# Pass 1 of the edge aggregation: the one-hot row pick for odd groups is moved one pair ahead, with a prologue and a spare pair at the end

A Trainium2 kernel in raw Bass, reviewed for correctness before it was run.

## The reference

~~~python
import numpy as np
import jax
import jax.numpy as jnp
def _softmax(x, axis=-1):
    return jax.nn.softmax(x, axis=axis)
def _gelu(x):
    return jax.nn.gelu(x, approximate=True)
def _silu(x):
    return jax.nn.silu(x)
def _sigmoid(x):
    return jax.nn.sigmoid(x)
def _layernorm(x, axis=-1, eps=1e-05):
    m = jnp.mean(x, axis=axis, keepdims=True)
    v = jnp.var(x, axis=axis, keepdims=True)
    return (x - m) / jnp.sqrt(v + eps)
def _scatter_add(tgt, idx, src, axis=0):
    return tgt.at[idx].add(src)
def _segment_sum(src, seg, n):
    return jax.ops.segment_sum(src, seg, n)
kernel_name = 'mk_gnn_resnorm_d2_gnn_r8_1fa59f'
def setup_inputs(seed: int=0):
    np.random.seed(seed)
    _w = jnp.asarray
    def _rec_inputs():
        import jax
        import jax.numpy as jnp
        _gk = jax.random.key(seed)
        x = -0.000202 + 1 * jax.random.normal(jax.random.fold_in(_gk, 1), (6250, 128), jnp.float32)
        src = jax.random.randint(jax.random.fold_in(_gk, 2), (100000,), 0, 6250, jnp.int32)
        dst = jax.random.randint(jax.random.fold_in(_gk, 3), (100000,), 0, 6250, jnp.int32)
        _o = jnp.argsort(dst, stable=True)
        src = src[_o]
        dst = dst[_o]
        edge_attr_128 = -8.16379e-05 + 0.999858 * jax.random.normal(jax.random.fold_in(_gk, 12), (100000, 128), jnp.float32)
        edge_weight = jax.random.uniform(jax.random.fold_in(_gk, 14), (100000,), jnp.float32, 0.0, 0.999998)
        return (x, src, dst, edge_attr_128, edge_weight)
    x, src, dst, edge_attr_128, edge_weight = _rec_inputs()
    def _L0_gnn_setup():
        import jax, jax.numpy as jnp
        import numpy as np
        N = 6250
        E = 75000
        D_IN = 128
        D_HID = 128
        def gcn_conv(x, src, dst, ew, W, b):
            n = x.shape[0]
            deg = jax.ops.segment_sum(ew, dst, num_segments=n)
            dinv = jnp.where(deg > 0, jax.lax.rsqrt(deg), 0.0)
            norm = dinv[src] * ew * dinv[dst]
            h = x @ W
            msg = h[src] * norm[:, None]
            out = jax.ops.segment_sum(msg, dst, num_segments=n)
            return out + b
        key = jax.random.key(seed)
        k1, k2, k3, k4, k5, k6, k7 = jax.random.split(key, 7)
        x = jax.random.normal(k1, (N, D_IN), dtype=jnp.float32)
        edge_index = jax.random.randint(k2, (2, E), 0, N, dtype=jnp.int64)
        edge_weight = jax.random.uniform(k3, (E,), dtype=jnp.float32)
        s1 = 1.0 / np.sqrt(D_IN)
        s2 = 1.0 / np.sqrt(D_HID)
        W1 = jax.random.uniform(k4, (D_IN, D_HID), dtype=jnp.float32, minval=-s1, maxval=s1)
        b1 = jax.random.uniform(k5, (D_HID,), dtype=jnp.float32, minval=-s1, maxval=s1)
        W2 = jax.random.uniform(k6, (D_HID, D_IN), dtype=jnp.float32, minval=-s2, maxval=s2)
        b2 = jax.random.uniform(k7, (D_IN,), dtype=jnp.float32, minval=-s2, maxval=s2)
        return {'x': x, 'edge_index': edge_index, 'edge_weight': edge_weight, 'W1': W1, 'b1': b1, 'W2': W2, 'b2': b2}
    _L0_gnn_all = _L0_gnn_setup()
    _L0_gnn_in = {k: v for k, v in _L0_gnn_all.items() if k in ('W1', 'b1', 'W2', 'b2')}
    del _L0_gnn_all
    def _L1_gnn_setup():
        import jax, jax.numpy as jnp
        import numpy as np
        NEG_SLOPE = 0.01
        key = jax.random.key(seed)
        ks = jax.random.split(key, 8)
        N, E, D = (6250, 100000, 128)
        return {'h': jax.random.normal(ks[0], (N, D), jnp.float32), 'r_h': jax.random.normal(ks[1], (E, D), jnp.float32), 'fc_w': jax.random.normal(ks[2], (D, D), jnp.float32) * 0.05, 'fc_r_w': jax.random.normal(ks[3], (D, D), jnp.float32) * 0.05, 'attn_w': jax.random.normal(ks[4], (1, 3 * D), jnp.float32) * 0.05, 'loop_w': jax.random.normal(ks[5], (D, D), jnp.float32) * 0.05, 'src': jax.random.randint(ks[6], (E,), 0, N, jnp.int32), 'dst': jax.random.randint(ks[7], (E,), 0, N, jnp.int32)}
    _L1_gnn_all = _L1_gnn_setup()
    _L1_gnn_in = {k: v for k, v in _L1_gnn_all.items() if k in ('fc_w', 'fc_r_w', 'attn_w', 'loop_w')}
    del _L1_gnn_all
    return {'x': x, 'src': src, 'dst': dst, 'edge_attr_128': edge_attr_128, 'edge_weight': edge_weight, 'L0_gnn_W1': _L0_gnn_in['W1'], 'L0_gnn_b1': _L0_gnn_in['b1'], 'L0_gnn_W2': _L0_gnn_in['W2'], 'L0_gnn_b2': _L0_gnn_in['b2'], 'L1_gnn_fc_w': _L1_gnn_in['fc_w'], 'L1_gnn_fc_r_w': _L1_gnn_in['fc_r_w'], 'L1_gnn_attn_w': _L1_gnn_in['attn_w'], 'L1_gnn_loop_w': _L1_gnn_in['loop_w']}
def reference(x, src, dst, edge_attr_128, edge_weight, L0_gnn_W1, L0_gnn_b1, L0_gnn_W2, L0_gnn_b2, L1_gnn_fc_w, L1_gnn_fc_r_w, L1_gnn_attn_w, L1_gnn_loop_w):
    import jax
    import jax.numpy as jnp
    def _L0_gnn_ref(x, edge_index, edge_weight, W1, b1, W2, b2):
        import jax, jax.numpy as jnp
        import numpy as np
        N = 6250
        E = 75000
        D_IN = 128
        D_HID = 128
        def gcn_conv(x, src, dst, ew, W, b):
            n = x.shape[0]
            deg = jax.ops.segment_sum(ew, dst, num_segments=n)
            dinv = jnp.where(deg > 0, jax.lax.rsqrt(deg), 0.0)
            norm = dinv[src] * ew * dinv[dst]
            h = x @ W
            msg = h[src] * norm[:, None]
            out = jax.ops.segment_sum(msg, dst, num_segments=n)
            return out + b
        n = x.shape[0]
        loops = jnp.arange(n, dtype=edge_index.dtype)
        src = jnp.concatenate([edge_index[0], loops])
        dst = jnp.concatenate([edge_index[1], loops])
        ew = jnp.concatenate([edge_weight, jnp.ones((n,), dtype=edge_weight.dtype)])
        h = gcn_conv(x, src, dst, ew, W1, b1)
        h = jax.nn.relu(h)
        h = gcn_conv(h, src, dst, ew, W2, b2)
        return jax.nn.sigmoid(h)
    def _L1_gnn_ref(h, r_h, fc_w, fc_r_w, attn_w, loop_w, src, dst):
        import jax, jax.numpy as jnp
        import numpy as np
        NEG_SLOPE = 0.01
        N, D = h.shape
        z = h @ fc_w.T
        rh = r_h @ fc_r_w.T
        zs = z[src]
        zd = z[dst]
        aw = attn_w.reshape(3, D)
        e = zs @ aw[0] + zd @ aw[1] + rh @ aw[2]
        e = jnp.where(e >= 0, e, NEG_SLOPE * e)
        m = jax.ops.segment_max(e, dst, num_segments=N)
        ex = jnp.exp(e - m[dst])
        den = jax.ops.segment_sum(ex, dst, num_segments=N)
        alpha = ex / den[dst]
        msg = alpha[:, None] * (zs + rh)
        agg = jax.ops.segment_sum(msg, dst, num_segments=N)
        out = jax.nn.relu(agg + z @ loop_w)
        return out
    edge_index = jnp.stack([src, dst])
    x = _layernorm(x + _L0_gnn_ref(x, edge_index, edge_weight, L0_gnn_W1, L0_gnn_b1, L0_gnn_W2, L0_gnn_b2), axis=-1)
    x = _layernorm(x + _L1_gnn_ref(x, edge_attr_128, L1_gnn_fc_w, L1_gnn_fc_r_w, L1_gnn_attn_w, L1_gnn_loop_w, src, dst), axis=-1)
    return x
_drawn_inputs = setup_inputs
def setup_inputs(seed=0):
    import zlib
    import numpy as np
    out = dict(_drawn_inputs(seed))
    spreads = {}
    factors = {'edge_weight': 8.0,
     'L0_gnn_W1': 8.0,
     'L0_gnn_b1': 8.0,
     'L0_gnn_W2': 4.435,
     'L0_gnn_b2': 3.865}
    for name, (base, spread) in spreads.items():
        noise = np.random.default_rng([zlib.crc32(name.encode()), seed]).standard_normal(out[name].shape)
        drawn = base * np.exp(spread * noise) if base else spread * noise
        out[name] = jnp.asarray(drawn.astype(out[name].dtype))
    for name, factor in factors.items():
        out[name] = (out[name] * factor).astype(out[name].dtype)
    return out
~~~

## The kernel before

This version passed the check below.

Parts that the change does not touch are left out, as marked.

~~~python
import concourse.bass as bass
from concourse import mybir
from contextlib import ExitStack
FP32 = mybir.dt.float32
BF16 = mybir.dt.bfloat16
I32 = mybir.dt.int32
ALU = mybir.AluOpType
ACT = mybir.ActivationFunctionType
AX = mybir.AxisListType
DVE, PE = mybir.EngineType.DVE, mybir.EngineType.PE
N, E, D = 6250, 100000, 128
P = 128
W = 128
GT = 8
GE = GT * P
G = -(-E // GE)
T = G * GT
EB = -(-T // P)
TP = EB * P
HG = G // 2
UG = 14
IT = G // UG
RG = 7
RTN = G // RG
RT = RG * GT
BACK = (0, 1, 2, 0, 1, 2, 3)
NBACK = max(BACK) + 1
RHS = (0, 1, 2, 3, 4) * 2 + (0, 1, 2, 3)
NRH = max(RHS) + 1
RS = RG + NBACK + NRH - 2
CREDIT = 16
NB = -(-N // P)
NC = 7
NCH = NB // NC
ACT_OH = 2
NV = 4
FB = 3 * NC
OUTB = (0, 1, 4, 5, 6, 7)
IDS = (0, 1, 0, 1, 0, 1, 0)
CB = 7
NP = NB // CB
DP = 4
AP = NP - DP
NLAST = N - (NB - 1) * P
NA = NB * P + W
FT = E // P
REST = FT - (EB - 1) * P
FR = E - FT * P
LP, LW = 125, 800
FAR = float(1 << 20)
BIG = 1.0e30
EPS = 1.0e-5
SLOPE = 0.01
assert G * GE == T * P and IT * UG == G and 2 * RG == UG and HG == RG * IT and TP - T >= RT and NCH * NC == NB and LP * LW == E
def build(nc, x, src, dst, edge_attr, edge_weight, W1, b1, W2, b2, fc_w, fc_r_w, attn_w, loop_w, out):
    ctx = ExitStack()
    with ctx:
        def sb(name, shape, dt=FP32):
            return ctx.enter_context(nc.sbuf_tensor(name, shape, dt))
        def sem(name):
            return ctx.enter_context(nc.semaphore(name))
        def scratch(name, shape, dt=FP32):
            return nc.dram_tensor(name, shape, dt).ap()
# ... lines 64 to 120 left out
        S = sb("S", [P, 2, GT, W])
        SH = S[:, :, :, :].bitcast(BF16)
# ... lines 123 to 162 left out
        ps = [ctx.enter_context(nc.psum_tensor(f"ps{k}", [P, 512], FP32)) for k in range(8)]
# ... lines 164 to 184 left out
        block = ctx.enter_context(nc.Block())
        def summed_by(p, n):
            return CREDIT + p * G + n
        def group(p, it, j):
            if p == 1:
                return it * UG + j, j % RG
            pair, fresh = divmod(j, 2)
            return it * RG + (pair + HG * fresh), pair if fresh else RG + BACK[pair % RG]
        def from_pool(p, q, k):
            return not (p == 1 and k == 0 and q % 2)
        def landed(p, slot, turns):
            return sum(16 for pp in range(p + 1) for t in range(turns if pp == p else RTN) for k in range(GT)
                       if from_pool(pp, t * RG + slot, k))
        def last_use(seq, j):
            return next(d for d in range(1, len(seq) + 1) if seq[(j - d) % len(seq)] == seq[j])
        def out_bank(r):
# ... lines 201 to 208 left out
        def ecols(q, n=GT):
            return bass.ds(q * GT, n)
        def erows(ap, first, n):
            return ap[first * P:(first + n) * P].rearrange("(t p) -> t p", p=P)
        @block.sync
        def _(sp):
# ... lines 215 to 246 left out
            sp.dma_start(rank_d.rearrange("(b t p) -> t b p", t=P, p=P), loH[:, :, :]).then_inc(s("lo_stored"), 16)
            def store_chunks(table, made, stored, rows=rows):
                with sp.Fori(0, NCH) as c:
                    for m, n in made:
                        sp.wait_ge(m, c * n + n)
                    sp.dma_start(table[bass.ds(c * NC * P, NC * P), :].rearrange("(b p) d -> p b d", p=P),
                                 rows[:, bass.ds(c * NC, NC), :]).then_inc(stored, 16)
            def park(r):
                with sp.Fori(0, RG) as t:
                    for j in range(RG):
                        sp.wait_ge(gathered[j], t * (16 * GT) + landed(2 * r, j, 1))
                        sp.dma_start(parked_d[bass.ds(t * RG + j, 1), :, :].rearrange("a p n -> (a p) n"),
                                     ring[:, j, :, :]).then_inc(parked[j], 16)
                for j in range(RG):
                    sp.wait_ge(parked[j], 16 * RG * (r + 1))
            def reload(p, t, j):
                sp.wait_ge(s("summed"), t * UG + (summed_by(p, 1) + 2 * (j - last_use(BACK, j))))
                sp.dma_start(ring[:, RG + BACK[j], :, :], parked_d[bass.ds(t * RG + j, 1), :, :].rearrange("a p n -> (a p) n")
                             ).then_inc(reloaded[BACK[j]], 16)
            park(0)
            with sp.Fori(0, IT) as t:
                for j in range(RG):
                    reload(0, t, j)
            def rh_rows(q, n=GT):
                return edge_attr[bass.ds(q * GE, n * P), :].rearrange("(t p) d -> p t d", p=P)
            def load_last_rh(tile, loaded, tails):
                sp.dma_start(tile[0:FR, FT - (G - 1) * GT, :], edge_attr[FT * P:E, :]).then_inc(s("tail_loaded"), 16)
                sp.wait_ge(s("tail_loaded"), 16 * tails)
                sp.dma_start(tile[:, 0:FT - (G - 1) * GT, :], rh_rows(G - 1, FT - (G - 1) * GT)).then_inc(loaded, 16)
            store_chunks(h1_d, [(s("h1_made"), NC)], s("h1_stored"))
            for j in range(2):
                sp.wait_ge(lo_loaded[j], 16 * (G // 2 + 1))
            def load_pair1(t, j, last=False):
                sp.wait_ge(s("ids_used"), t * RG + (j + 3 - last_use(IDS, j)))
                sp.dma_start(ids[:, IDS[j], :], src[bass.ds((t * UG + (2 * j + 1)) * GE, P)].rearrange("(a e) -> a e", a=1)
                             .broadcast_to([P, P])).then_inc(ids_loaded[IDS[j]], 16)
                for h in range(2):
                    n = 2 * j + h
                    sp.wait_ge(s("rh_dotted"), t * UG + (n + 1))
                    if last and h:
                        load_last_rh(rh[:, 1], rh_loaded[1], 1)
                    else:
                        sp.dma_start(rh[:, h], rh_rows(t * UG + n)).then_inc(rh_loaded[h], 16)
            with sp.Fori(0, IT - 1) as t:
                for j in range(RG):
                    load_pair1(t, j)
            for j in range(RG):
                load_pair1(IT - 1, j, j == RG - 1)
            store_chunks(x2_d, X2_MADE, s("x2_stored"), xsb)
            park(1)
            sp.wait_ge(s("selected"), 2 * G + 1)
            for j in range(2):
                sp.wait_ge(lo_loaded[j], 16 * (G + 2))
                sp.wait_ge(rank_loaded[j], 16 * (G // 2 + 1))
            def load_pair(t, j, last=False):
                reload(2, t, j)
                for h in range(2):
                    n = 2 * j + h
                    q, _ = group(2, t, n)
                    sp.wait_ge(s("summed"), t * UG + (summed_by(2, 1) + n - last_use(RHS, n)))
                    if last and h:
                        load_last_rh(rhv[RHS[n]], rh2_loaded[RHS[n]], 2)
                    else:
                        sp.dma_start(rhv[RHS[n]], rh_rows(q)).then_inc(rh2_loaded[RHS[n]], 16)
            with sp.Fori(0, IT - 1) as t:
# ... lines 312 to 315 left out
            with any_wide(sp):
                sp.wait_ge(s("summed"), summed_by(2, G))
                with sp.Fori(0, G - 1) as g:
                    sp.wait_ge(s("wide_group"), g + (3 * G + 1))
# ... lines 320 to 322 left out
            with sp.Fori(0, NCH - 1) as c:
                sp.wait_ge(s("out_made"), c + 2)
                sp.dma_start(out[bass.ds(c * NC * P, NC * P), :].rearrange("(b p) d -> p b d", p=P),
                             xsb[:, bass.ds(c * NC, NC), :]).then_inc(s("out_stored"), 16)
            sp.wait_ge(s("out_made"), NCH + 1)
            sp.dma_start(out[(NCH - 1) * NC * P:(NB - 1) * P, :].rearrange("(b p) d -> p b d", p=P),
# ... lines 329 to 332 left out
        def _(pool):
# ... lines 334 to 346 left out
            def turn(p, table, t, half, free, before):
                pool.wait_ge(s("staged"), t + (p * RTN + 1))
                for j in range(RG):
# ... lines 350 to 358 left out
                    if j == RG // 2:
# ... lines 360 to 362 left out
                        pool.sem_inc(s("pool_passed"))
                        nc.gpsimd.tensor_copy(stage[:, 1 - half, :], srcC[:, bass.ds(t * RT + RT, RT)]).then_inc(s("staged"), 1)
            def parked_pass(p, table):
                r = p // 2
                turn(p, table, 0, 0, lambda j: None, p and (lambda m: landed(p, m, 0)))
                with pool.Fori(0, RG // 2) as i:
                    for h in range(2):
                        turn(p, table, i * 2 + (1 + h), 1 - h, lambda j: pool.wait_ge(parked[j], i * 32 + 16 * (r * RG + 1 + h)),
                             lambda m: i * (2 * 16 * GT) + landed(p, m, 1 + h))
                turn(p, table, RG, 1, lambda j: pool.wait_ge(parked[j], 16 * RG * (r + 1)), lambda m: landed(p, m, RG))
                with pool.Fori(0, RG // 2) as i:
                    for h in range(2):
                        turn(p, table, i * 2 + (RG + 1 + h), h,
                             lambda j: pool.wait_ge(s("summed"), i * (2 * UG) + (summed_by(p, 2 * j + 2) + h * UG)),
                             lambda m: i * (2 * 16 * GT) + landed(p, m, RG + 1 + h))
            def wide_gathers(p, table):
                pool.wait_ge(s("summed"), summed_by(p, G))
                with any_wide(pool):
                    with pool.Fori(0, G) as g:
# ... lines 382 to 395 left out
            with pool.Fori(0, RTN // 2) as i:
                for h in range(2):
                    turn(1, h1_d, i * 2 + h, h, lambda j: pool.wait_ge(s("summed"), i * UG + (summed_by(1, j + 1) + (h - 1) * RG)),
                         lambda m: i * (landed(1, m, 2) - landed(1, m, 0)) + landed(1, m, h))
            wide_gathers(1, h1_d)
# ... lines 401 to 407 left out
        def _(pe):
            nbatch = 0
            pe.wait_ge(s("ident_made"), 1)
            def rows_to_cols(tile, ready, count):
                nonlocal nbatch
                pe.wait_ge(ready, count)
                for h in range(2):
                    if nbatch >= 2:
# ... lines 416 to 475 left out
            for c in range(NCH):
                pe.wait_ge(s("x1_made"), c + 1)
                for b in range(NC):
                    if b % 4 == 0:
                        pe.wait_ge(s("x1_evac"), c * 2 + (b // 4 + 1))
                    last = nc.tensor.transpose(ps[b // 4][:, (b % 4) * P:(b % 4 + 1) * P],
                                               rows[:, c * NC + b, :], ident[:, :])
                    if b in (3, NC - 1):
                        last.then_inc(s("x1_turned"), 1)
            def lookups(r):
                with pe.Fori(0, G // 2) as i:
                    for j in range(2):
                        pe.wait_ge(s("onehot_built"), i * 2 + (j + 1 + r * (G + 1)))
                        for k in range(GT):
                            for part in range(3):
                                last = nc.tensor.matmul(ps[4 + j][:, 64 * k:64 * k + NB], ohL[:, j, k * P:(k + 1) * P], tab[:, part, :],
                                                        start=(part == 0), stop=(part == 2))
                        for k in range(GT if r else 0):
                            for part in range(3):
                                last = nc.tensor.matmul(ps[2 + j][:, k:k + 1], ohR[:, j, k * P:(k + 1) * P],
                                                        s1w[:, part, bass.ds(i * 2 + j, 1)], start=(part == 0), stop=(part == 2))
                        last.then_inc(s("looked_up"), 1)
            pe.sem_inc(s("summed"), CREDIT)
            pe.wait_ge(s("tables_split"), 1)
            lookups(0)
            def slot_loads(loaded, seq, it, j, before=0):
                uses = seq.count(seq[j])
                pe.wait_ge(loaded[seq[j]], it * (16 * uses) + 16 * (before * uses + seq[:j + 1].count(seq[j])))
            def sum_pass(p):
                with pe.Fori(0, IT) as it:
                    for j in range(UG):
                        _, slot = group(p, 0, j)
                        if p == 1:
                            pe.wait_ge(gathered[slot], it * (landed(1, slot, 2) - landed(1, slot, 0)) + landed(1, slot, j // RG + 1))
                        elif j % 2:
                            pe.wait_ge(gathered[slot], it * (16 * GT) + landed(p, slot, RG + 1))
                        else:
                            slot_loads(reloaded, BACK, it, j // 2, p // 2 * IT)
                        pe.wait_ge(s("S_built"), it * UG + (p * (G + 1) + j + 1))
                        if p == 1 and j % 2:
                            pe.wait_ge(s("assisted"), it * RG + (j // 2 + 1))
                        for k in range(GT):
                            last = nc.tensor.matmul(ps[2 + j % 2][:, 0:W], ring[:, slot, k, :], S[:, j % 2, k, :],
                                                    start=(k == 0), stop=(k == GT - 1))
                        if p == 2:
                            slot_loads(rh2_loaded, RHS, it, j)
                            for k in range(GT):
                                last = nc.tensor.matmul(ps[2 + j % 2][:, W:2 * W], rhv[RHS[j]][:, k, :], S[:, j % 2, k, :],
                                                        start=(k == 0), stop=(k == GT - 1))
                        last.then_inc(s("summed"), 1)
                        if p == 1 and j % 2 == 0:
                            m = j // 2
                            for c in range(NP):
                                if c < DP:
                                    pe.wait_ge(s("oh_built"), it * (RG * DP) + (m * DP + c + 2))
                                    piece = ohV[:, c % 2]
                                else:
                                    pe.wait_ge(s("oh_built_act"), it * (RG * AP) + (AP + m * AP + c - DP + 1))
                                    piece = ohA[:, (c - DP) % 2]
                                for b in range(CB):
                                    last = nc.tensor.matmul(ps[6][:, 0:D], piece[:, b, :], rows[:, c * CB + b, :],
                                                            start=(c + b == 0), stop=(c == NP - 1 and b == CB - 1))
                                last.then_inc(s("oh_used"), 1)
            pe.sem_inc(s("oh_used"), NP)
            sum_pass(0)
            with any_wide(pe):
                wide_sums(1, (0, P, lambda k: ring[:, 0, k, :]))
            def layer(weight, ready, count, made, evac, turned, free, prod, rows=rows):
                pe.wait_ge(ready, count)
                for b in range(NB):
                    pe.wait_ge(free, b + 1)
                    nc.tensor.matmul(ps[4 + b % NC % 4][:, 0:D], acc[:, 0, b * P:(b + 1) * P], weight[:, :],
                                     start=True, stop=True).then_inc(prod, 1)
                for c in range(NCH):
                    for m, n in made:
                        pe.wait_ge(m, (c + 1) * n)
                    for b in range(NC):
                        if b % 4 == 0:
                            pe.wait_ge(evac, c * 2 + (b // 4 + 1))
                        last = nc.tensor.transpose(ps[b // 4][:, (b % 4) * P:(b % 4 + 1) * P],
                                                   rows[:, c * NC + b, :], ident[:, :])
                        if b in (3, NC - 1):
                            last.then_inc(turned, 1)
            layer(w1, s("sums_made"), 1, [(s("h1_made"), NC)], s("h1_evac"), s("h1_turned"), s("l1_free"), s("l1_prod"))
            sum_pass(1)
            with any_wide(pe):
                wide_sums(2, (0, P, lambda k: ring[:, 0, k, :]))
            layer(w2, s("sums_made"), 2, X2_MADE,
                  s("x2_evac"), s("x2_turned"), s("l2_free"), s("l2_prod"), xsb)
            pe.wait_ge(s("x2_evac"), 2 * NCH + 2)
            for b in range(NB):
                last = nc.tensor.matmul(ps[6][:, 2 * b:2 * b + 2], x2T[:, b * P:(b + 1) * P], v01[:, :], start=True, stop=True)
            last.then_inc(s("scores"), 1)
            pe.wait_ge(s("tables_split"), 2)
            for part in range(3):
                last = nc.tensor.transpose(ps[1][0:NB, part * 64:(part + 1) * 64].bitcast(BF16), s1p[:, part, :], ident_h[:, :])
            last.then_inc(s("s1_turned"), 1)
            pe.wait_ge(s("s1_loaded"), 16)
            with pe.Fori(0, IT) as it:
                first = bases(PE, it * UG, UG)
                for j in range(UG):
                    last = nc.tensor.matmul(ps[7][:, bass.ds(it * UG + j, 1)], s1P[:, bass.ds(first[j], W)], ones_h[:, :],
                                            start=True, stop=True)
                last.then_inc(s("windows"), 1)
            pe.wait_ge(s("tables_split"), 4)
            lookups(1)
            with any_wide(pe):
                with pe.Fori(0, NB) as r:
                    pe.wait_ge(s("wide_s1_used"), r + 1)
                    nc.tensor.matmul(ps[2][:, 0:P], S[:, 1, 0, :], x2T[:, bass.ds(r * P, P)], start=True, stop=True
                                     ).then_inc(s("wide_s1"), 1)
            pe.wait_ge(s("e_cols"), 1)
# ... lines 588 to 618 left out
        def _(act):
            act.wait_ge(s("flag_made"), 1)
            act.wait_ge(s("ew_split"), 1)
            with act.Fori(0, IT) as it:
                for j in range(UG):
# ... lines 624 to 632 left out
                    act.sem_inc(s("act_passed"))
                    nc.scalar.activation(SH[:, j % 2, GT - ACT_OH:GT, 0:W], far[:, j % 2, :, :], ACT.Relu, scale=-1.0, bias=1.0
                                         ).then_inc(s("deg_onehot_act"), 1)
            act.wait_ge(s("deg_made"), 1)
# ... lines 637 to 640 left out
            nc.scalar.activation(dtmp[:, 0, :], dtmp[:, 0, :], ACT.Sqrt).then_inc(s("deg_root"), 1)
            def evacuate(turned, count, evac, dest, col0, ready=None):
                with act.Fori(0, NCH) as c:
                    for h in range(2):
                        n = 4 if h == 0 else NC - 4
                        act.wait_ge(turned, c * 2 + (h + 1 + count))
                        act.sem_inc(s("act_passed"))
                        nc.scalar.copy(dest[:, bass.ds(c * (NC * P) + h * 4 * P, n * P)], ps[h][:, 0:n * P]
                                       ).then_inc(evac, 1)
            evacuate(s("x1_turned"), 0, s("x1_evac"), acc[:, 0, :], 0)
            def load_lo(r):
                def one(q, j):
                    for dram, tile, loaded in ((lo_d, loB, lo_loaded[j]), (rank_d, rankB, rank_loaded[j]))[:1 + r]:
                        act.dma_start(tile[:, j, :], dram[bass.ds(q * GE, GE)].rearrange("(a n) -> a n", a=1)
                                      .broadcast_to([P, GE])).then_inc(loaded, 16)
                for j in range(2):
                    one(j, j)
                with act.Fori(1, G // 2 + 1) as i:
                    for j in range(2):
                        act.wait_ge(s("onehot_built"), i * 2 + (j - 1 + r * (G + 1)))
                        one(i * 2 + j, j)
            act.wait_ge(s("lo_stored"), 32)
            load_lo(0)
            for b in range(NB):
                act.wait_ge(s("l1_free"), b + 4)
                last = nc.scalar.activation(rows[:, b, :], u[:, b % NC, :], ACT.Relu, scale=dinv[:, b:b + 1])
                last.then_inc(s("h1_made"), 1)
            evacuate(s("h1_turned"), 0, s("h1_evac"), acc[:, 0, :], 0)
            act.sem_inc(s("oh_built_act"), AP)
            act.wait_ge(s("blk0_made"), 1)
            with act.Fori(0, IT) as it:
                for m in range(RG):
                    act.wait_ge(s("ids_used"), it * RG + (m + 3))
                    for a in range(AP):
                        c = DP + a
                        act.wait_ge(s("oh_used"), it * (RG * NP) + (NP + m * NP + (c - 1 if a > 1 else 0 if a == 0 else c - NP + 1)))
                        act.wait_ge(s("oh_built_act"), it * (RG * AP) + (AP + m * AP + a))
                        act.sem_inc(s("act_passed"))
                        for b in range(CB):
                            last = nc.scalar.activation(farA[:, b, :], away, ACT.Abs, bias=nblk0[:, c * CB + b:c * CB + b + 1])
                        last.then_inc(s("far_made"), 1)
                        act.wait_ge(s("far_made"), it * (RG * AP) + (m * AP + a + 1))
                        act.sem_inc(s("act_passed"))
                        nc.scalar.activation(ohA[:, a % 2, :, :], farA[:, :, :], ACT.Relu, scale=-1.0, bias=1.0
                                             ).then_inc(s("oh_built_act"), 1)
                    _, slot = group(1, 0, 2 * m + 1)
                    act.wait_ge(s("oh_used"), it * (RG * NP) + (m + 2) * NP)
                    act.wait_ge(s("summed"), it * UG + (summed_by(1, 2 * m + 2) - RG))
                    act.sem_inc(s("act_passed"))
                    nc.scalar.copy(ring[:, slot, 0, :], ps[6][:, 0:D]).then_inc(s("assisted"), 1)
            for b in range(NB):
                act.wait_ge(s("l2_free"), b + 4)
                nc.scalar.activation(pre1[:, b, :], pre1[:, b, :], ACT.Sigmoid).then_inc(s("l2_sigm"), 1)
            act.wait_ge(s("stats_made"), 1)
            nc.scalar.activation(sd[:, :], mv[:, :, 1], ACT.Sqrt, bias=epsc[:, 0:1]).then_inc(s("std_made"), 1)
            act.wait_ge(s("scale_made"), 1)
            for c in range(NCH):
                for b in range(c * NC + NV, (c + 1) * NC):
                    last = nc.scalar.activation(xsb[:, b, :], pre1[:, b, :], ACT.Identity, scale=rs[:, b:b + 1], bias=nmr[:, b:b + 1])
                last.then_inc(s("x2_made_act"), 1)
            evacuate(s("x2_turned"), 0, s("x2_evac"), x2T[:, :], 0)
            act.wait_ge(s("s1_rows"), 1)
            act.dma_start(s1_d[:, :].rearrange("k (a p) -> a k p", p=P), s1rows[:, :, :]).then_inc(s("s1_stored"), 16)
            act.wait_ge(s("s1_stored"), 16)
            act.wait_ge(s("s1_cleared"), 1)
# ... lines 706 to 721 left out
            for c in range(NCH):
                blks = slice(c * NC, (c + 1) * NC)
                act.wait_ge(s("stats_made"), c + 2)
                nc.scalar.activation(sd[:, blks], mv[:, blks, 1], ACT.Sqrt, bias=epsc[:, 0:1]).then_inc(s("std_made"), 1)
                act.wait_ge(s("scale_made"), c + 2)
                for b in range(c * NC, (c + 1) * NC):
# ... lines 728 to 730 left out
        def _(dve):
# ... lines 732 to 741 left out
            v.tensor_scalar(ident_h[:, :], iota[:, :], pidx[:, 0:1], None, ALU.is_equal)
            v.tensor_scalar(ident[:, :], iota[:, :], pidx[:, 0:1], None, ALU.is_equal).then_inc(s("ident_made"), 1)
            dve.wait_ge(s("src_loaded"), 16 * (EB + 1))
            v.tensor_copy(rowF[:, 1], srcR).then_inc(s("rowF_made"), 1)
            v.tensor_scalar(loI, srcR, P - 1, None, ALU.bitwise_and).then_inc(s("lo_split"), 1)
            ncol = [0]
            def cols_from(dest):
# ... lines 749 to 800 left out
            dve.wait_ge(s("awT_copied"), 1)
            v.tensor_copy(a2B[:, :], awT[:, 2:3].broadcast_to([P, P])).then_inc(s("awT_copied"), 1)
            dve.wait_ge(s("wprod"), 2)
            v.tensor_copy(v01[:, :], ps[4][:, 0:2])
# ... lines 805 to 814 left out
            def wide_sums(ph, w, target, psum):
# ... lines 816 to 819 left out
                with dve.Fori(0, G) as g:
# ... lines 821 to 826 left out
                    with dve.Fori(0, NB) as r:
# ... lines 828 to 832 left out
                        v.tensor_tensor(win, psum, win, ALU.add)
                        v.tensor_scalar(dst_e, dst_e, float(P), None, ALU.subtract).then_inc(s("wide_added"), 1)
                        dve.wait_ge(s("wide_added"), g * NB + r + (n + 2))
            def deg_onehot(q, slot):
                for k in range(GT - ACT_OH):
                    last = v.tensor_scalar(SH[:, slot, k, 0:W], iota_h[:, :], rankC[:, bass.ds(q * GT + k, 1)], None, ALU.is_equal)
# ... lines 839 to 854 left out
            link(v.tensor_scalar(dinv[:, :], ps[7][:, 0:NB], 1.0, None, ALU.add))
            v.tensor_scalar(dtmp[:, 0, :], dinv[:, :], 1e-30, None, ALU.max).then_inc(s("deg_clamped"), 1)
            link(v.tensor_scalar(dtmp[:, 1, :], dinv[:, :], 0.0, None, ALU.is_gt))
            dve.wait_ge(s("deg_root"), 1)
# ... lines 859 to 900 left out
            link(v.tensor_tensor(t2C[:, 0:T], t2C[:, 0:T], ewC[:, 0:T], ALU.mult))
            def build_S(q, slot, wcols, between=None):
                for k in range(GT):
                    col = bass.ds(q * GT + k, 1)
# ... lines 905 to 908 left out
            def edge_pass(p, wcols):
                naccs = 2 if p == 2 else 1
                build_S(0, 0, wcols)
                with dve.Fori(0, IT) as it:
                    if p == 1:
                        first = bases(DVE, it * UG, UG)
                    else:
                        halves = bases(DVE, it * RG, RG), bases(DVE, it * RG + HG, RG)
                        first = [halves[j % 2][j // 2] for j in range(UG)]
                    for j in range(UG):
                        q, _ = group(p, it, j)
                        if p == 1:
                            pass1_step(q, it, j)
                        else:
                            build_S(group(p, it, j + 1)[0], (j + 1) % 2, wcols)
                        win = acc[:, 0:naccs, bass.ds(first[j], W)]
                        dve.wait_ge(s("acc_added"), it * UG + (p * (G + 1) + j + 1))
                        dve.wait_ge(s("summed"), it * UG + summed_by(p, j + 1))
                        v.tensor_tensor(win, ps[2 + j % 2][:, 0:naccs * W].rearrange("p (a w) -> p a w", a=naccs), win, ALU.add
                                        ).then_inc(s("acc_added"), 1)
            dve.sem_inc(s("acc_added"), 1)
            edge_pass(0, t2C)
            dve.wait_ge(s("acc_added"), G + 1)
            with any_wide(dve):
                wide_sums(1, t2C, lambda r: acc[:, 0:1, bass.ds(r * P, P)],
                          ps[2][:, 0:W].rearrange("p (a w) -> p a w", w=W))
            dve.sem_inc(s("sums_made"), 1)
            dve.sem_inc(s("l1_free"), 3)
            dve.sem_inc(s("h1_evac"), 2)
            for b in range(NB):
                dve.wait_ge(s("l1_prod"), b + 1)
                if b >= NC:
                    dve.wait_ge(s("h1_made"), b - NC + 1)
                v.scalar_tensor_tensor(u[:, b % NC, :], ps[4 + b % NC % 4][:, 0:D], dinv[:, b:b + 1], b1B[:, :], ALU.mult, ALU.add
                                       ).then_inc(s("l1_free"), 1)
            def pass1_step(q, it, j):
                def piece(c):
                    m = j // 2
                    dve.wait_ge(s("oh_used"), it * (RG * NP) + (NP + m * NP + (c - 1 if c > 1 else c + DP - 1 - NP)))
                    v.tensor_tensor(ohV[:, c % 2, :, :], away.unsqueeze(1).broadcast_to([P, CB, P]),
                                    blk0[:, c * CB:(c + 1) * CB].unsqueeze(2).broadcast_to([P, CB, P]), ALU.is_equal
                                    ).then_inc(s("oh_built"), 1)
                pieces = j % 2 == 0
                if pieces:
                    m = j // 2
                    uses = IDS.count(IDS[m])
                    dve.wait_ge(ids_loaded[IDS[m]], it * (16 * uses) + 16 * IDS[:m + 1].count(IDS[m]))
                    dve.wait_ge(s("oh_built"), it * (RG * DP) + (m * DP + 1))
                    dve.wait_ge(s("oh_built_act"), it * (RG * AP) + (m + 1) * AP)
                    dve.sem_inc(s("dve_passed"))
                    v.tensor_scalar(away, ids[:, IDS[m], :], pidx[:, 0:1], None, ALU.subtract).then_inc(s("ids_used"), 1)
                    dve.wait_ge(s("ids_used"), it * RG + (m + 3))
                build_S(q + 1, (j + 1) % 2, ewC, piece if pieces else None)
                dve.wait_ge(rh_loaded[j % 2], it * (16 * UG // 2) + (16 * (j // 2 + 1)))
                dve.sem_inc(s("dve_passed"))
                for k in range(GT):
                    last = v.scalar_tensor_tensor(rh[:, j % 2, k, :], rh[:, j % 2, k, :], 1.0, v2B[:, :], ALU.mult, ALU.mult,
                                                  accum_out=t2C[:, bass.ds(q * GT + k, 1)])
                last.then_inc(s("rh_dotted"), 1)
            dve.sem_inc(s("ids_used"), 2)
            dve.sem_inc(s("rh_dotted"), 2)
            dve.sem_inc(s("oh_built"), 1)
            v.tensor_scalar(nblk0, iota[:, 0:NB], -float(P), None, ALU.mult)
            v.tensor_scalar(blk0, iota[:, 0:NB], float(P), None, ALU.mult).then_inc(s("blk0_made"), 1)
            dve.wait_ge(s("blk0_made"), 1)
            dve.wait_ge(s("h1_evac"), 2 * NCH + 2)
            dve.sem_inc(s("acc_added"), 1)
            edge_pass(1, ewC)
            dve.wait_ge(s("acc_added"), 2 * G + 2)
            with any_wide(dve):
                wide_sums(2, ewC, lambda r: acc[:, 0:1, bass.ds(r * P, P)],
                          ps[2][:, 0:W].rearrange("p (a w) -> p a w", w=W))
            dve.sem_inc(s("sums_made"), 1)
            dve.sem_inc(s("l2_free"), 3)
            dve.sem_inc(s("x2_evac"), 2)
            dve.wait_ge(s("h1_stored"), 16 * NCH)
            LAG = 3
            for b in range(NB + LAG):
                if b < NB:
                    dve.wait_ge(s("l2_prod"), b + 1)
                    v.scalar_tensor_tensor(pre1[:, b, :], ps[4 + b % NC % 4][:, 0:D], dinv[:, b:b + 1], b2B[:, :], ALU.mult, ALU.add
                                           ).then_inc(s("l2_free"), 1)
                if b >= LAG:
# ... lines 992 to 1000 left out
            for c in range(NCH):
                for b in range(c * NC, c * NC + NV):
                    last = v.tensor_scalar(xsb[:, b, :], pre1[:, b, :], mv[:, b, 0:1], rs[:, b:b + 1], ALU.subtract, ALU.mult)
                last.then_inc(s("x2_made"), 1)
            dve.wait_ge(s("x2_made"), NCH)
# ... lines 1006 to 1021 left out
            with any_wide(dve):
                dst_e, got, here = (wide_e[:, k, :] for k in range(3))
                v.memset(iow[:, :], 0.0)
                v.tensor_copy(S[:, 1, 0, :], v01[:, 1:2].broadcast_to([P, P])).then_inc(s("wide_s1_used"), 1)
                dve.sem_inc(s("wide_s1_added"), 1)
                dve.wait_ge(s("wide_s1_used"), 1)
                with dve.Fori(0, NB) as r:
                    dve.wait_ge(s("wide_s1"), r + 1)
                    dve.sem_inc(s("dve_passed"))
                    with dve.Fori(0, G) as g:
# ... lines 1032 to 1034 left out
                        dve.wait_ge(s("wide_s1_step"), r * (4 * G) + g * 4 + 1)
                        v.tensor_scalar(dst_e, dst_e, iow[:, 0:1], None, ALU.subtract).then_inc(s("wide_s1_step"), 1)
                        dve.wait_ge(s("wide_s1_step"), r * (4 * G) + g * 4 + 2)
                        for k in range(GT):
# ... lines 1039 to 1045 left out
                        v.tensor_tensor(eC[:, ecols(g)], eC[:, ecols(g)], here, ALU.add).then_inc(s("wide_s1_added"), 1)
                    v.tensor_scalar(iow[:, :], iow[:, :], float(P), None, ALU.add).then_inc(s("wide_s1_used"), 1)
                    dve.wait_ge(s("wide_s1_used"), r + 2)
                dve.wait_ge(s("wide_s1_added"), NB * G + 1)
# ... lines 1050 to 1078 left out
            run_scan(tL, mL, penN[:, :], ALU.add, ALU.max, -BIG, True)
            v.tensor_tensor(eL, eL, tL, ALU.subtract).then_inc(s("e_shifted"), 1)
            dve.wait_ge(s("e_exp"), 1)
            run_scan(mL, eL, sameL[:, :], ALU.mult, ALU.add, 0.0, False)
# ... lines 1083 to 1106 left out
            LAG = 2
# ... lines 1108 to 1122 left out
_INS = ['x', 'src', 'dst', 'edge_attr_128', 'edge_weight', 'L0_gnn_W1', 'L0_gnn_b1', 'L0_gnn_W2', 'L0_gnn_b2', 'L1_gnn_fc_w', 'L1_gnn_fc_r_w', 'L1_gnn_attn_w', 'L1_gnn_loop_w']
_OUTS = [((6250, 128), 'float32')]
def kernel(**inputs):
# ... lines 1126 to 1131 left out
    for name in _INS:
        a = _np.ascontiguousarray(inputs[name])
        arrays[f"in_{name}_dram"] = a
        args.append(nc.dram_tensor(f"in_{name}_dram", a.shape, _mybir.dt.from_np(a.dtype), kind="ExternalInput").ap())
    for i, (shape, dtype) in enumerate(_OUTS):
        dt = _mybir.dt.from_np(_np.dtype(dtype))
        args.append(nc.dram_tensor(f"out_{i}_dram", shape, dt, kind="ExternalOutput").ap())
# ... lines 1139 to 1143 left out
~~~

## The change

In pass 1 the first tile of every odd group is picked out of SBUF by one-hot matmuls into `ps[6]`, which ScalarE then copies into the ring. The change software-pipelines that work by one pair. While pair m is summed, ids, one-hot pieces and the pick for pair m+1 are made, with pieces 0 to 3 after the even group and 4 to 6 after the odd one, so that PE no longer waits for a pick it has only just issued. A prologue (`load_ids(0, -1, 1)`, `away_from(0, -1)`, `pick_pieces(0, -1, range(NP))`, `assist(0, -1)`) makes the first pair, and the last trip makes one spare pair from group 1's ids so that the loop body stays uniform.

~~~diff
--- before.py
+++ after.py
@@ -275,19 +275,22 @@
                 sp.dma_start(tile[:, 0:FT - (G - 1) * GT, :], rh_rows(G - 1, FT - (G - 1) * GT)).then_inc(loaded, 16)
             store_chunks(h1_d, [(s("h1_made"), NC)], s("h1_stored"))
             for j in range(2):
                 sp.wait_ge(lo_loaded[j], 16 * (G // 2 + 1))
+            def load_ids(t, j, q):
+                sp.wait_ge(s("ids_used"), t * RG + (j + 4 - last_use(IDS, j)))
+                sp.dma_start(ids[:, IDS[j], :], src[bass.ds(q * GE, P)].rearrange("(a e) -> a e", a=1).broadcast_to([P, P])
+                             ).then_inc(ids_loaded[IDS[j]], 16)
             def load_pair1(t, j, last=False):
-                sp.wait_ge(s("ids_used"), t * RG + (j + 3 - last_use(IDS, j)))
-                sp.dma_start(ids[:, IDS[j], :], src[bass.ds((t * UG + (2 * j + 1)) * GE, P)].rearrange("(a e) -> a e", a=1)
-                             .broadcast_to([P, P])).then_inc(ids_loaded[IDS[j]], 16)
+                load_ids(t, j, 1 if last else t * UG + (2 * j + 3))
                 for h in range(2):
                     n = 2 * j + h
                     sp.wait_ge(s("rh_dotted"), t * UG + (n + 1))
                     if last and h:
                         load_last_rh(rh[:, 1], rh_loaded[1], 1)
                     else:
                         sp.dma_start(rh[:, h], rh_rows(t * UG + n)).then_inc(rh_loaded[h], 16)
+            load_ids(0, -1, 1)
             with sp.Fori(0, IT - 1) as t:
                 for j in range(RG):
                     load_pair1(t, j)
             for j in range(RG):
@@ -512,9 +515,9 @@
                         else:
                             slot_loads(reloaded, BACK, it, j // 2, p // 2 * IT)
                         pe.wait_ge(s("S_built"), it * UG + (p * (G + 1) + j + 1))
                         if p == 1 and j % 2:
-                            pe.wait_ge(s("assisted"), it * RG + (j // 2 + 1))
+                            pe.wait_ge(s("assisted"), it * RG + (j // 2 + 2))
                         for k in range(GT):
                             last = nc.tensor.matmul(ps[2 + j % 2][:, 0:W], ring[:, slot, k, :], S[:, j % 2, k, :],
                                                     start=(k == 0), stop=(k == GT - 1))
                         if p == 2:
@@ -522,21 +525,24 @@
                             for k in range(GT):
                                 last = nc.tensor.matmul(ps[2 + j % 2][:, W:2 * W], rhv[RHS[j]][:, k, :], S[:, j % 2, k, :],
                                                         start=(k == 0), stop=(k == GT - 1))
                         last.then_inc(s("summed"), 1)
-                        if p == 1 and j % 2 == 0:
-                            m = j // 2
-                            for c in range(NP):
-                                if c < DP:
-                                    pe.wait_ge(s("oh_built"), it * (RG * DP) + (m * DP + c + 2))
-                                    piece = ohV[:, c % 2]
-                                else:
-                                    pe.wait_ge(s("oh_built_act"), it * (RG * AP) + (AP + m * AP + c - DP + 1))
-                                    piece = ohA[:, (c - DP) % 2]
-                                for b in range(CB):
-                                    last = nc.tensor.matmul(ps[6][:, 0:D], piece[:, b, :], rows[:, c * CB + b, :],
-                                                            start=(c + b == 0), stop=(c == NP - 1 and b == CB - 1))
-                                last.then_inc(s("oh_used"), 1)
+                        if p == 1:
+                            pick_pieces(it, j // 2, range(DP, NP) if j % 2 else range(DP))
+            def pick_pieces(it, m, pieces):
+                if pieces[0] == 0:
+                    pe.wait_ge(s("assisted"), it * RG + (m + 2))
+                for c in pieces:
+                    if c < DP:
+                        pe.wait_ge(s("oh_built"), it * (RG * DP) + ((m + 1) * DP + c + 2))
+                        piece = ohV[:, c % 2]
+                    else:
+                        pe.wait_ge(s("oh_built_act"), it * (RG * AP) + (AP + (m + 1) * AP + c - DP + 1))
+                        piece = ohA[:, (c - DP) % 2]
+                    for b in range(CB):
+                        last = nc.tensor.matmul(ps[6][:, 0:D], piece[:, b, :], rows[:, c * CB + b, :],
+                                                start=(c + b == 0), stop=(c == NP - 1 and b == CB - 1))
+                    last.then_inc(s("oh_used"), 1)
             pe.sem_inc(s("oh_used"), NP)
             sum_pass(0)
             with any_wide(pe):
                 wide_sums(1, (0, P, lambda k: ring[:, 0, k, :]))
@@ -556,8 +562,10 @@
                                                    rows[:, c * NC + b, :], ident[:, :])
                         if b in (3, NC - 1):
                             last.then_inc(turned, 1)
             layer(w1, s("sums_made"), 1, [(s("h1_made"), NC)], s("h1_evac"), s("h1_turned"), s("l1_free"), s("l1_prod"))
+            pe.sem_inc(s("assisted"), 1)
+            pick_pieces(0, -1, range(NP))
             sum_pass(1)
             with any_wide(pe):
                 wide_sums(2, (0, P, lambda k: ring[:, 0, k, :]))
             layer(w2, s("sums_made"), 2, X2_MADE,
@@ -667,28 +675,32 @@
                 last.then_inc(s("h1_made"), 1)
             evacuate(s("h1_turned"), 0, s("h1_evac"), acc[:, 0, :], 0)
             act.sem_inc(s("oh_built_act"), AP)
             act.wait_ge(s("blk0_made"), 1)
+            def assist(it, m):
+                n = m + 1
+                act.wait_ge(s("ids_used"), it * RG + (n + 3))
+                for a in range(AP):
+                    c = DP + a
+                    act.wait_ge(s("oh_used"), it * (RG * NP) + (NP + n * NP + (c - 1 if a > 1 else 0 if a == 0 else c - NP + 1)))
+                    act.wait_ge(s("oh_built_act"), it * (RG * AP) + (AP + n * AP + a))
+                    act.sem_inc(s("act_passed"))
+                    for b in range(CB):
+                        last = nc.scalar.activation(farA[:, b, :], away, ACT.Abs, bias=nblk0[:, c * CB + b:c * CB + b + 1])
+                    last.then_inc(s("far_made"), 1)
+                    act.wait_ge(s("far_made"), it * (RG * AP) + (n * AP + a + 1))
+                    act.sem_inc(s("act_passed"))
+                    nc.scalar.activation(ohA[:, a % 2, :, :], farA[:, :, :], ACT.Relu, scale=-1.0, bias=1.0
+                                         ).then_inc(s("oh_built_act"), 1)
+                _, slot = group(1, 0, 2 * n + 1)
+                act.wait_ge(s("oh_used"), it * (RG * NP) + (n + 2) * NP)
+                act.wait_ge(s("summed"), it * UG + (summed_by(1, 2 * n + 2) - RG))
+                act.sem_inc(s("act_passed"))
+                nc.scalar.copy(ring[:, slot, 0, :], ps[6][:, 0:D]).then_inc(s("assisted"), 1)
+            assist(0, -1)
             with act.Fori(0, IT) as it:
                 for m in range(RG):
-                    act.wait_ge(s("ids_used"), it * RG + (m + 3))
-                    for a in range(AP):
-                        c = DP + a
-                        act.wait_ge(s("oh_used"), it * (RG * NP) + (NP + m * NP + (c - 1 if a > 1 else 0 if a == 0 else c - NP + 1)))
-                        act.wait_ge(s("oh_built_act"), it * (RG * AP) + (AP + m * AP + a))
-                        act.sem_inc(s("act_passed"))
-                        for b in range(CB):
-                            last = nc.scalar.activation(farA[:, b, :], away, ACT.Abs, bias=nblk0[:, c * CB + b:c * CB + b + 1])
-                        last.then_inc(s("far_made"), 1)
-                        act.wait_ge(s("far_made"), it * (RG * AP) + (m * AP + a + 1))
-                        act.sem_inc(s("act_passed"))
-                        nc.scalar.activation(ohA[:, a % 2, :, :], farA[:, :, :], ACT.Relu, scale=-1.0, bias=1.0
-                                             ).then_inc(s("oh_built_act"), 1)
-                    _, slot = group(1, 0, 2 * m + 1)
-                    act.wait_ge(s("oh_used"), it * (RG * NP) + (m + 2) * NP)
-                    act.wait_ge(s("summed"), it * UG + (summed_by(1, 2 * m + 2) - RG))
-                    act.sem_inc(s("act_passed"))
-                    nc.scalar.copy(ring[:, slot, 0, :], ps[6][:, 0:D]).then_inc(s("assisted"), 1)
+                    assist(it, m)
             for b in range(NB):
                 act.wait_ge(s("l2_free"), b + 4)
                 nc.scalar.activation(pre1[:, b, :], pre1[:, b, :], ACT.Sigmoid).then_inc(s("l2_sigm"), 1)
             act.wait_ge(s("stats_made"), 1)
@@ -940,26 +952,28 @@
                 if b >= NC:
                     dve.wait_ge(s("h1_made"), b - NC + 1)
                 v.scalar_tensor_tensor(u[:, b % NC, :], ps[4 + b % NC % 4][:, 0:D], dinv[:, b:b + 1], b1B[:, :], ALU.mult, ALU.add
                                        ).then_inc(s("l1_free"), 1)
+            def away_from(it, m):
+                uses = IDS.count(IDS[m]) if m >= 0 else 0
+                first = 1 if IDS[m] == IDS[-1] else 0
+                dve.wait_ge(ids_loaded[IDS[m]], it * (16 * uses) + 16 * (first + IDS[:m + 1].count(IDS[m])))
+                dve.wait_ge(s("oh_built"), it * (RG * DP) + ((m + 1) * DP + 1))
+                dve.wait_ge(s("oh_built_act"), it * (RG * AP) + (m + 2) * AP)
+                dve.sem_inc(s("dve_passed"))
+                v.tensor_scalar(away, ids[:, IDS[m], :], pidx[:, 0:1], None, ALU.subtract).then_inc(s("ids_used"), 1)
+                dve.wait_ge(s("ids_used"), it * RG + (m + 4))
+            def piece(it, m, c):
+                dve.wait_ge(s("oh_used"), it * (RG * NP) + (NP + (m + 1) * NP + (c - 1 if c > 1 else c + DP - 1 - NP)))
+                v.tensor_tensor(ohV[:, c % 2, :, :], away.unsqueeze(1).broadcast_to([P, CB, P]),
+                                blk0[:, c * CB:(c + 1) * CB].unsqueeze(2).broadcast_to([P, CB, P]), ALU.is_equal
+                                ).then_inc(s("oh_built"), 1)
             def pass1_step(q, it, j):
-                def piece(c):
-                    m = j // 2
-                    dve.wait_ge(s("oh_used"), it * (RG * NP) + (NP + m * NP + (c - 1 if c > 1 else c + DP - 1 - NP)))
-                    v.tensor_tensor(ohV[:, c % 2, :, :], away.unsqueeze(1).broadcast_to([P, CB, P]),
-                                    blk0[:, c * CB:(c + 1) * CB].unsqueeze(2).broadcast_to([P, CB, P]), ALU.is_equal
-                                    ).then_inc(s("oh_built"), 1)
-                pieces = j % 2 == 0
-                if pieces:
-                    m = j // 2
-                    uses = IDS.count(IDS[m])
-                    dve.wait_ge(ids_loaded[IDS[m]], it * (16 * uses) + 16 * IDS[:m + 1].count(IDS[m]))
-                    dve.wait_ge(s("oh_built"), it * (RG * DP) + (m * DP + 1))
-                    dve.wait_ge(s("oh_built_act"), it * (RG * AP) + (m + 1) * AP)
-                    dve.sem_inc(s("dve_passed"))
-                    v.tensor_scalar(away, ids[:, IDS[m], :], pidx[:, 0:1], None, ALU.subtract).then_inc(s("ids_used"), 1)
-                    dve.wait_ge(s("ids_used"), it * RG + (m + 3))
-                build_S(q + 1, (j + 1) % 2, ewC, piece if pieces else None)
+                if j % 2 == 0:
+                    away_from(it, j // 2)
+                    build_S(q + 1, (j + 1) % 2, ewC, lambda c: piece(it, j // 2, c))
+                else:
+                    build_S(q + 1, (j + 1) % 2, ewC)
                 dve.wait_ge(rh_loaded[j % 2], it * (16 * UG // 2) + (16 * (j // 2 + 1)))
                 dve.sem_inc(s("dve_passed"))
                 for k in range(GT):
                     last = v.scalar_tensor_tensor(rh[:, j % 2, k, :], rh[:, j % 2, k, :], 1.0, v2B[:, :], ALU.mult, ALU.mult,
@@ -972,8 +986,11 @@
             v.tensor_scalar(blk0, iota[:, 0:NB], float(P), None, ALU.mult).then_inc(s("blk0_made"), 1)
             dve.wait_ge(s("blk0_made"), 1)
             dve.wait_ge(s("h1_evac"), 2 * NCH + 2)
             dve.sem_inc(s("acc_added"), 1)
+            away_from(0, -1)
+            for c in range(DP):
+                piece(0, -1, c)
             edge_pass(1, ewC)
             dve.wait_ge(s("acc_added"), 2 * G + 2)
             with any_wide(dve):
                 wide_sums(2, ewC, lambda r: acc[:, 0:1, bass.ds(r * P, P)],
~~~

## The check

The check is the build for the chip, then a run in the instruction-level simulator with its race detector on. The run must end, and the outputs must be finite and agree with the reference within bounds. The ways it can end:

A. it passes
B. a data race: two accesses to the same memory (SBUF, PSUM or DRAM) that nothing orders, a PSUM bank conflict among them
C. a semaphore race: a wait that different increments can meet, or an increment or clear that is not ordered with a wait and can change what the wait sees
D. deadlock or hang: instructions wait on each other for ever, whether the build finds the cycle, the simulator stops, or the run times out
E. NaN or inf turns up in an output or on the way
F. wrong values: finite, but they differ from the reference by more than the check allows
G. a read of memory that was never written or still holds another tile's data, or an access out of bounds
H. the build refuses the kernel: no space, an operand or instruction that the hardware rules do not allow, or a check of the builder such as low-precision accumulation
I. the chip stops the program with an error

## The review, before the run

Constants: G=98, UG=14, IT=7, RG=7, NP=7, DP=4, AP=3. Pass 1 now makes 50 picks: one in the prologue, 48 for later pairs and one spare.

**Counts, pair n = m+1**
- `ids_used`: 2 credits + 50 = 52. The last ACT wait is 42+7+3 = 52. Safe.
- `ids_loaded`: slot 0 gets one prologue load and four per trip, which is what `first` adds. Slot 1 gets three per trip. Safe.
- `load_ids` reuse: consuming (t, j-d) gives `t*7+j-d+4`, which is the wait. Safe.
- `oh_built`: 1+4·50 = 201. PE's last wait is 168+28+3+2 = 201. Safe.
- `oh_built_act`: 3+3·50 = 153. PE's last wait is 126+3+21+3 = 153. Safe.
- `oh_used`: 7+7·50 = 357. ACT's last wait is 294+63 = 357. Safe.
- `assisted`: 1+50 = 51. PE's odd group waits for `it*RG + (j // 2 + 2)`, at most 50. Pair m's copy brings the count to it·7+m+2, so each real pair is covered.

**Buffers inside the loop**
- `ohV`: pieces 0 and 1 wait for pieces 2 and 3 of the previous pair, and pieces 2 and 3 for 0 and 1 of the same pair. `ohA` has the matching waits.
- `away` is rewritten only after `oh_built_act` reaches `(m + 2) * AP`, so ACT has finished reading it.
- The copy into the ring waits for `summed_by(1, 2 * n + 2) - RG`, the slot's previous user. In the prologue this is 93 groups of pass 0, and slot 1 is last used there by the 88th. Safe.
- The spare pair's slot is 15 % 7 = 1, whose last sum is group 8. Pass 2's gather into it follows ACT's later sigmoid and the x2 store. Safe.

**Deadlock.** DVE's piece 2 at step 2m needs PE's piece 0, issued after group 2m. That group's S was built at step 2m-1. PE's wait for pair m's copy needs no piece issued later than those after group 2m-1. The prologue resolves in the same way. No cycle found.

**Bounds.** The last real ids load ends at 97·1024+128 = 99456. The spare uses group 1, which avoids group 99.

**`ps[6]` on entry.** `layer(w1)` writes it last for b=48. DVE's read leads through `l1_free` and `h1_made` to PE, which waits for 49 before its last transposes, so the prologue pick is ordered. The `ps[6]` accumulation group stays open over a `ps[3]` group, but the banks differ.

**`ps[6]` on exit: the place that deserves the least trust.** The spare pair's pieces 4 to 6 are issued after group 13 of the last trip. `oh_used` then reaches 357 and ACT runs `nc.scalar.copy(ring[:, slot, 0, :], ps[6][:, 0:D]).then_inc(s("assisted"), 1)`, the 51st count. PE's highest wait on `assisted` is 50, so nobody waits for 51.

PE then runs `layer(w2, s("sums_made"), 2, ...)`. `ps[4 + b % NC % 4]` is `ps[6]` for b=2, and the waits before that write are `sums_made` ≥ 2 and `l2_free` ≥ 3. DVE supplies both, and the three `l2_free` are plain credits.

DVE cannot carry ACT's order here. Its last wait on ACT is `oh_built_act` ≥ 126+24 = 150, the pair before the spare one. Its final `summed` comes from group 13, which needed only `assisted` 50. The any-wide branch appears on SP, Pool, PE and DVE in the visible code, and not on ACT.

So ACT's read of `ps[6]` and PE's overwrite of it have no ordering path. The copied value is thrown away, so the numbers would survive. It is nevertheless an unordered read and write of one PSUM bank by two engines, and the Trainium skill's PSUM page makes same-bank, same-quadrant overlap a collision error. In the old code PE waited for the 49th and last copy before group 13, which closed this path.

Chances: A 9, B 83, C 2, D 2, E 0.5, F 1, G 1, H 1, I 0.5.

Forecast: B

## The result

The version failed with a data race.

~~~text
PsumBankConflict: PSUM bank conflict (core 0): Activation READ(ps6) and the earlier PE WRITE(ps6) both use PSUM bank 6, partitions 0-31, and nothing orders them: the earlier instruction is PE instruction #7350 and engine Activation is only synchronized with PE instructions through #7347. Two engines may not access one 2048-byte PSUM bank within the same 32-partition quadrant at the same time, reads included and whether or not their bytes overlap (here partitions 0-127 on PE and 0-127 on Activation): the bank is one single-ported RAM per partition and the hardware does not arbitrate. On trn2 the NEFF runs to completion and NRT reports TRAINIUM_NC_ERROR_TYPE_PSUM_COLLISION (NRT_EXEC_COMPLETED_WITH_ERR, code 1004), a colliding read can return corrupted data and a colliding Activation or DVE write is mostly dropped; measured for every pairing of a PE write, an Activation read or write and a DVE read or write in one block, clean across quadrants and across banks. Order the two with a semaphore wait, or put them on different banks. (neuron-cc's scheduler fences such pairs, in a pass concourse does not run; Tile serializes the accesses to each PSUM bank.)
Prior Instruction I-5713 :  PE Matmult wait:S[l2_free]>=3 out=[dt.float32@ps6_set:[[512, 128], [1, 128]]] in=[dt.float32@w2_set:[[128, 128], [1, 128]], dt.float32@acc_set+256:[[12800, 128], [1, 128]]] start_tensor_calc=True stop_tensor_calc=True tile_size=(128, 128) tile_position=(0, 0)  update:S[l2_prod]++1
Current Instruction I-8164 : ACT TensorCopy out=[dt.float32@ring_set+1024:[[14336, 128], [1, 128]]] in=[dt.float32@ps6_set:[[512, 128], [1, 128]]]  update:S[assisted]++1
~~~

## The repair

A later version passed the same check. Against the failing version:

~~~diff
--- before.py
+++ after.py
@@ -562,18 +562,19 @@
                                                    rows[:, c * NC + b, :], ident[:, :])
                         if b in (3, NC - 1):
                             last.then_inc(turned, 1)
             layer(w1, s("sums_made"), 1, [(s("h1_made"), NC)], s("h1_evac"), s("h1_turned"), s("l1_free"), s("l1_prod"))
             pe.sem_inc(s("assisted"), 1)
             pick_pieces(0, -1, range(NP))
             sum_pass(1)
             with any_wide(pe):
                 wide_sums(2, (0, P, lambda k: ring[:, 0, k, :]))
+            pe.wait_ge(s("assisted"), HG + 2)
             layer(w2, s("sums_made"), 2, X2_MADE,
                   s("x2_evac"), s("x2_turned"), s("l2_free"), s("l2_prod"), xsb)
             pe.wait_ge(s("x2_evac"), 2 * NCH + 2)
             for b in range(NB):
                 last = nc.tensor.matmul(ps[6][:, 2 * b:2 * b + 2], x2T[:, b * P:(b + 1) * P], v01[:, :], start=True, stop=True)
             last.then_inc(s("scores"), 1)
             pe.wait_ge(s("tables_split"), 2)
             for part in range(3):
                 last = nc.tensor.transpose(ps[1][0:NB, part * 64:(part + 1) * 64].bitcast(BF16), s1p[:, part, :], ident_h[:, :])
~~~

## Why

The change makes pass 1 pick one pair ahead. The prologue makes the first pair, and each of the 49 in-loop calls `assist(it, m)` copies the pair after its own. ScalarE therefore makes 50 copies out of `ps[6]`. With the credit from `pe.sem_inc(s("assisted"), 1)`, `assisted` ends at 51.

Inside pass 1, PE's waits never reach 51. The odd group waits for `it*RG + (j // 2 + 2)`, which at it=6, j=13 is 42+8 = 50. The wait in `pick_pieces`, `it*RG + (m + 2)`, also ends at 42+8 = 50. The 51st count comes from the spare pair's copy, `nc.scalar.copy(ring[:, slot, 0, :], ps[6][:, 0:D])`, and nothing waits for it.

The end of pass 1 runs in this order:

1. PE sums group 13 of the last trip and increments `summed`. It then issues the spare pair's pieces 4 to 6 into `ps[6]`, which brings `oh_used` to 357.
2. ScalarE's last copy waits for `oh_used` ≥ `it * (RG * NP) + (n + 2) * NP`, which with it=6 and n=7 is 6·49 + 9·7 = 294 + 63 = 357. From here it may read `ps[6]`.
3. Before its last add DVE waits for group 13's `summed` and its own `acc_added`, and `sums_made` follows after the any-wide branch. None of the printed waits on that path needs the spare copy.
4. PE enters `layer(w2, s("sums_made"), 2, ...)`. The write for b=2 goes to `ps[4 + b % NC % 4]`, which is `ps[6]`, after `pe.wait_ge(free, b + 1)`. That is `l2_free` ≥ 3, already met by the credits of `dve.sem_inc(s("l2_free"), 3)`.

Steps 2 and 4 have no ordering path. The message names this pair. The prior instruction waits for `l2_free` ≥ 3, reads `w2_set` and `acc_set+256` (b=2 times 128) and writes `ps6`. The current one reads `ps6`, writes `ring_set+1024` (slot 1, since (2·7+1) % 7 = 1) and increments `assisted`. The bound "only synchronized with PE instructions through #7347" fits the last pick matmul, three before #7350. That numbering is inferred, not printed.

In the version before, there were 49 copies and no credit. PE's last odd group waited for 42+7 = 49, so every copy was finished before the layer began. The change raised the final count from 49 to 51 but PE's highest wait only from 49 to 50, which left the spare copy outside every wait.

The repair is one line, `pe.wait_ge(s("assisted"), HG + 2)`, placed before `layer(w2, ...)`. HG is 49, so it waits for 51: the credit plus all 50 copies. Each copy increments on its own completion, so PE's write to `ps[6]` now follows ScalarE's last read. This cures the fault by real ordering. It cannot deadlock with that copy, whose `oh_used` and `summed` needs are met by PE work issued earlier.

The repair diff holds no other change. The pipelined counts for `ids_used`, `oh_built` and `oh_built_act` stay as they were, and the later version passed with them. Leaving out the spare pick in the last trip would also remove the unread copy; not run.

## On a chip

Yes, if the two accesses overlap: the Trainium skill's PSUM page says that a TensorE write and a ScalarE read on the same bank and quadrant raise `PSUM_COLLISION`, with status 1004, and that colliding reads mostly get wrong data. By the code the spare copy's value is never used, so the expected harm is the error status rather than a wrong output. Whether the two overlap in time on a chip is not run, though PE can go from the last pick almost straight to the layer's first matmuls if `sums_made` is already met.

## The review in hindsight

The review forecast B and named the pair the tool reported: the spare copy's read of `ps[6]` and the `layer(w2)` write at b=2. The step that decided it was following the last count past the end of the loop: "the 51st count. PE's highest wait on `assisted` is 50, so nobody waits for 51." It then closed the other routes, noting that the three `l2_free` are plain credits and that DVE's last wait on ACT is 150, one pair short. Comparing with the old wait for the 49th copy showed why the earlier version was ordered. No step of it is contradicted by the run.

## What to carry to other kernels

When a loop is pipelined one step ahead, count the extra work its last trip produces and find who waits for that work's final completion, even if its result is thrown away. A discarded read still occupies its PSUM bank in the quadrants it touches, and another engine's write to the same bank and quadrant in the next phase must be ordered after it. Credits given to a semaphore at a phase change do not show that another engine's earlier reads of the buffer are finished unless the engine that gives them has waited for those reads, so check what wait orders the first uses they let through.
